# A change to a kernel

A Trainium2 kernel in Tile for eight cores. Each change is traced through the code before it is run; then its result is given, and at the end why.

## The inputs

From the reference program:

~~~python
kernel_name = 'mk_prb_d1_jaxref_r4_d640e3'
~~~

The reference program's inputs, by name, type and shape, before any split over the cores:

~~~text
L0_attn_hidden_states: bfloat16 [16, 512, 256]
L0_attn_up_w: bfloat16 [512, 256]
L0_attn_gate_w: bfloat16 [512, 256]
L0_attn_conv_w: bfloat16 [512, 4]
L0_attn_conv_b: bfloat16 [512]
L0_attn_q_w: bfloat16 [64, 512]
L0_attn_k_w: bfloat16 [64, 512]
L0_attn_g_w: bfloat16 [64, 512]
L0_attn_g_b: bfloat16 [64]
L0_attn_tau_w: bfloat16 [64, 512]
L0_attn_tau_b: bfloat16 [64]
L0_attn_ig_w1: bfloat16 [16, 512]
L0_attn_ig_w2: bfloat16 [512, 16]
L0_attn_ig_b2: bfloat16 [512]
L0_attn_residual_weight: bfloat16 [512]
L0_attn_norm_weight: bfloat16 [512]
L0_attn_down_w: bfloat16 [256, 512]
L0_ffn_w1_w: bfloat16 [1024, 256]
L0_ffn_w1_s: bfloat16 [1024]
L0_ffn_w2_w: bfloat16 [1024, 256]
L0_ffn_w2_s: bfloat16 [1024]
L0_ffn_h1_w: bfloat16 [1024, 1024]
L0_ffn_h1_s: bfloat16 [1024]
L0_ffn_h2_w: bfloat16 [1024, 1024]
L0_ffn_h2_s: bfloat16 [1024]
L0_ffn_w3_w: bfloat16 [256, 1024]
L0_ffn_w3_s: bfloat16 [256]
~~~

## The kernel

This version passes the check below.

~~~python
import numpy as np
from concourse import mybir
from concourse.bass import AP
from concourse.masks import make_identity
from concourse.libnrt import PhysicalAddress, get_dma_mask_from_physical, logical_to_physical_core_id
BF = mybir.dt.bfloat16
F = mybir.dt.float32
U8 = mybir.dt.uint8
AF = mybir.ActivationFunctionType
OP = mybir.AluOpType
ALL8 = ("core_a", "core_b", "hbm")
def input_shard_spec():
    return {
        "L0_attn_hidden_states": (ALL8, None, None),
        "L0_ffn_w1_w": (ALL8, None),
        "L0_ffn_w2_w": (ALL8, None),
        "L0_ffn_h1_w": (ALL8, None),
        "L0_ffn_h2_w": (ALL8, None),
        "L0_ffn_w3_w": (None, ALL8),
    }
NARM = 512
LEVELS_FINE = (16, 8, 4, 2, 1)
def _masks():
    m = np.zeros((128, 6, 32), np.uint8)
    j = np.arange(32)[:, None]
    i = np.arange(32)[None, :]
    for n, h in enumerate(LEVELS_FINE):
        ok = (j // (2 * h) == i // (2 * h)) & (j % (2 * h) < h) & (i % (2 * h) >= h)
        m[:, n, :] = np.tile(ok, (4, 1))
    m[:, 5, :] = np.tile(j == i, (4, 1))
    return m
def kernel(tc, ins, outs):
    nc = tc.nc
    V, G, S, T = nc.vector, nc.gpsimd, nc.scalar, nc.tensor
    A = lambda n: ins["L0_attn_" + n]
    W = lambda n: ins["L0_ffn_" + n]
    import contextlib
    with contextlib.ExitStack() as es:
        p = es.enter_context(tc.sbuf_pool(name="main", bufs=1))
        wk = es.enter_context(tc.sbuf_pool(name="work", bufs=2))
        pp = es.enter_context(tc.psum_pool(name="psum", bufs=1))
        def mm():
            return pp.tile([128, 512], F, tag="mm", bufs=6, name="mm")
        def tp(shape, dt):
            return pp.tile(shape, dt, tag="tp", bufs=2, name="tp")
        EN = mybir.EngineType
        es.enter_context(tc.manual_schedule(engines={EN.Activation, EN.DVE, EN.PE, EN.Pool, EN.SP}))
        ident = p.tile([128, 128], BF, name="ident")
        x_sb = p.tile([128, 8, 256], BF, name="x_sb")
        xv = A("hidden_states").rearrange("b (t p) d -> p b t d", p=128)
        w12 = p.tile([128, 2, 256], BF, name="w12")
        qkgt = p.tile([128, 2, 512], BF, name="qkgt", tag="sh2")
        upw = p.tile([128, 4, 256], BF, name="upw", tag="sh0")
        ig1w = p.tile([16, 512], BF, name="ig1w")
        ig2w = p.tile([128, 4, 16], BF, name="ig2w")
        s3row = p.tile([128, 256], BF, name="s3row")
        cwb = p.tile([128, 4, 4], BF, name="cwb")
        msk = p.tile([128, 6, 32], U8, name="msk")
        NA, NB = 20, 30
        vrowA = p.tile([NA, 128], BF, name="vrowA")
        vrowB = p.tile([NB, 128], BF, name="vrowB")
        off, vsrc = {}, {}
        for vrow, grp in ((vrowA, (("cb", A("conv_b"), 4), ("s1", W("w1_s"), 8), ("s2", W("w2_s"), 8))),
                          (vrowB, (("sh1", W("h1_s"), 8), ("sh2", W("h2_s"), 8), ("igb", A("ig_b2"), 4),
                                   ("rw", A("residual_weight"), 4), ("nw", A("norm_weight"), 4)))):
            r0 = 0
            for nm, src, n in grp:
                off[nm] = (vrow is vrowB, r0)
                vsrc[nm] = (vrow[r0:r0 + n, :], src.rearrange("(t p) -> t p", p=128))
                r0 += n
        for nm in ("g_b", "tau_b"):
            off[nm] = (True, r0)
            vsrc[nm] = (vrowB[r0:r0 + 1, :].rearrange("o (b k) -> o b k", b=2), A(nm).rearrange("(o b k) -> o b k", o=1, b=1).to_broadcast([1, 2, 64]))
            r0 += 1
        col = lambda nm, i=0: vecs[off[nm][0]][:, off[nm][1] + i:off[nm][1] + i + 1]
        Q, Q2 = nc.sync.dma_start, nc.scalar.dma_start
        Q3 = nc.gpsimd.dma_start
        QT = nc.sync.dma_start_transpose
        Q(out=x_sb[:, 0:2, :], in_=xv[:, 0, 0:2])
        Q2(out=x_sb[:, 2:4, :], in_=xv[:, 0, 2:4])
        make_identity(nc, ident[:])
        Q(out=w12[:, 0], in_=W("w1_w")[:, :])
        Q2(out=w12[:, 1], in_=W("w2_w")[:, :])
        Q(out=upw[:], in_=A("up_w").rearrange("(t p) i -> p t i", p=128))
        Q(out=x_sb[:, 4:8, :], in_=xv[:, 1])
        for k in ("s1", "s2", "cb"):
            Q3(out=vsrc[k][0], in_=vsrc[k][1])
        Q(out=cwb[:], in_=A("conv_w").rearrange("(t p) w -> p t w", p=128))
        for n, nm in enumerate(("q_w", "k_w", "g_w", "tau_w")):
            Q(out=qkgt[64 * (n % 2):64 * (n % 2) + 64, n // 2, :], in_=A(nm)[:, :])
        for k in ("sh1", "sh2", "igb", "rw", "nw", "g_b", "tau_b"):
            Q(out=vsrc[k][0], in_=vsrc[k][1])
        Q(out=s3row[:], in_=W("w3_s").rearrange("(o n) -> o n", o=1).to_broadcast([128, 256]))
        Q(out=ig1w[:], in_=A("ig_w1")[:, :])
        Q(out=ig2w[:], in_=A("ig_w2").rearrange("(t p) r -> p t r", p=128))
        Q(out=msk[:], in_=nc.inline_tensor(_masks(), name="level_masks_c")[:, :, :])
        epsc = p.tile([128, 1], F, name="epsc")
        zeros = p.tile([128, 512], BF, name="zeros", tag="ksq")
        V.memset(zeros[:], 0.0)
        V.memset(epsc[:], 1e-5)
        S.preload_act_table_set("abs_reciprocal_sqrt_and_small")
        mhalf = p.tile([128, 8], F, name="mhalf")
        V.memset(mhalf[:], -0.5)
        lnc = p.tile([128, 1], F, name="lnc")
        V.memset(lnc[:], float(8 * np.log(2.0)))
        ones1 = p.tile([128, 2], BF, name="ones1")
        V.memset(ones1[:], 1.0)
        onesf = p.tile([128, 1], F, name="onesf")
        V.memset(onesf[:], 1.0)
        xT = p.tile([128, 4, 2, 516], BF, name="xT", tag="r2")
        V.memset(xT[:, :, :, 0:4], 0.0)
        ones_bd = p.tile([128, 128], BF, name="ones_bd")
        V.memset(ones_bd[:], 0.0)
        V.memset(ones_bd[0:64, 0:64], 1.0)
        V.memset(ones_bd[64:128, 64:128], 1.0)
        igA = p.tile([128, 4, 32], BF, name="igA")
        V.memset(igA[:], 0.0)
        igB = p.tile([128, 4, 4, 32], BF, name="igB")
        V.memset(igB[:], 0.0)
        fd = p.tile([128, 2, 4, 32], BF, name="fd")
        AT = p.tile([128, 2, 4, 512], BF, name="AT")
        st = p.tile([128, 8, 6], F, name="st")
        mv = p.tile([128, 8, 2], F, name="mv")
        rstd = p.tile([128, 8], F, name="rstd")
        xn = p.tile([128, 8, 256], BF, name="xn", tag="sh8")
        xnT = p.tile([128, 2, 1024], BF, name="xnT")
        mA = p.tile([128, 2, 2, 128], BF, name="mA")
        mB = p.tile([128, 8, 128], BF, name="mB", tag="sh6")
        mC = p.tile([128, 10, 128], BF, name="mC", tag="sh7")
        eA = p.tile([128, 2, 8, 2, 128], BF, name="eA", tag="r1")
        eB = p.tile([128, 8, 8, 128], BF, name="eB", tag="r0")
        eC = p.tile([128, 8, 10, 128], BF, name="eC")
        shT = p.tile([128, 4, 2, 512], BF, name="shT")
        sg = p.tile([128, 4, 2, 512], BF, name="sg")
        hA = p.tile([128, 8, 1024], BF, name="hA")
        hB = p.tile([128, 8, 1024], BF, name="hB")
        vecs = [p.tile([128, NA], F, name="vecA"), p.tile([128, NB], F, name="vecB")]
        cw = p.tile([128, 4, 4], F, name="cw")
        gbh = p.tile([128, 5], F, name="gbh")
        def warm(n):
            ps = mm()
            for _ in range(n):
                T.matmul(ps[:], lhsT=zeros[:, 0:128], rhs=zeros[:], start=True, stop=True)
        def stat(*tiles):
            for t in tiles:
                V.bn_stats(st[:, t, :], x_sb[:, t, :])
            for t in tiles:
                V.bn_aggr(mv[:, t, :], st[:, t, :])
        def rstd_of(t0, t1):
            sl = slice(t0, t1)
            if t0 < 4:
                S.activation(rstd[:, sl], mv[:, sl, 1], AF.Abs_reciprocal_sqrt, bias=epsc[:, 0:1])
            else:
                V.tensor_scalar(rstd[:, sl], mv[:, sl, 1], 1e-5, None, op0=OP.add)
                G.tensor_tensor(rstd[:, sl], rstd[:, sl], mhalf[:, sl], op=OP.pow)
        def vec_of(i, vrow, n):
            ps = tp([128, n], BF)
            T.transpose(ps[:], vrow[:], ident[0:n, 0:n])
            V.tensor_copy(vecs[i][:], ps[:])
        def normed(b):
            for t in range(4 * b, 4 * b + 4):
                V.tensor_scalar(xn[:, t, :], x_sb[:, t, :], mv[:, t, 0:1], rstd[:, t:t + 1], op0=OP.subtract, op1=OP.mult)
        def xnT_of(b, evac):
            pss = [tp([128, 4, 128], BF) for _ in range(2)]
            for t in range(4):
                for kt in range(2):
                    T.transpose(pss[kt][:, t, :], xn[:, 4 * b + t, kt * 128:kt * 128 + 128], ident[:])
            for kt, e in enumerate(evac):
                e(xnT[:, kt, 512 * b:512 * b + 512], pss[kt][:].rearrange("p t c -> p (t c)"))
        def up(t, b, ev):
            ps = mm()
            for kt in range(2):
                T.matmul(ps[:], lhsT=upT[:, kt, t * 128:t * 128 + 128], rhs=xnT[:, kt, b * 512:b * 512 + 512], start=kt == 0, stop=kt == 1)
            ev(xT[:, t, b, 4:516], ps[:])
        def gate(t, b):
            ps = mm()
            for kt in range(2):
                T.matmul(ps[:], lhsT=gateT[:, kt, t * 128:t * 128 + 128], rhs=xnT[:, kt, b * 512:b * 512 + 512], start=kt == 0, stop=kt == 1)
            th = p.tile([128, 512], F, name="th", tag=f"th{(t + b) % 2}")
            S.activation(th[:], ps[:], AF.Tanh, scale=0.5)
            V.scalar_tensor_tensor(sg[:, t, b, :], th[:], 1.0, ps[:], op0=OP.add, op1=OP.mult)
        cvs = {}
        def conv(t, E, b0=0, b1=2, last=None):
            if t not in cvs:
                cvs[t] = wk.tile([128, 2, 512], BF, name=f"c0_{t}", bufs=1)
            c0 = cvs[t][:, b0:b1]
            if E is G:
                E.tensor_scalar(c0, xT[:, t, b0:b1, 1:513], cw[:, t, 0:1], col("cb", t), op0=OP.mult, op1=OP.add)
            else:
                S.activation(c0, xT[:, t, b0:b1, 1:513], AF.Identity, bias=col("cb", t), scale=cw[:, t, 0:1])
            yield
            c1 = None
            for j in range(1, 4):
                if c1 is None or (j == 3 and last):
                    E = last if j == 3 and last else E
                    c1 = p.tile([128, b1 - b0, 512], BF, name="c1", tag="th0" if E is V else "th1")
                E.tensor_scalar(c1[:], xT[:, t, b0:b1, 1 + j:513 + j], cw[:, t, j:j + 1], 0.0, op0=OP.mult, op1=OP.add)
                yield
                E.tensor_tensor(c0, c0, c1[:], op=OP.add)
                yield
        def conv_silu(t):
            S.activation(shT[:, t], cvs[t][:], AF.Silu)
        def l1_mm(b, m):
            pa, pb = mm(), mm()
            for w, ps in ((0, pa), (1, pb)):
                for kt in range(2):
                    T.matmul(ps[:], lhsT=eA[:, w, m, kt, :], rhs=xnT[:, kt, b * 512:b * 512 + 512], start=kt == 0, stop=kt == 1)
            return b, m, pa, pb
        def l1_out(b, m, pa, pb):
            sil = wk.tile([128, 512], BF, name="sil", bufs=3)
            S.activation(sil[:], pa[:], AF.Silu, scale=col("s1", m))
            V.scalar_tensor_tensor(hA[:, m, b * 512:b * 512 + 512], pb[:], col("s2", m), sil[:], op0=OP.mult, op1=OP.mult)
        def l1(b, m):
            l1_out(*l1_mm(b, m))
        def take(gen, n):
            for _ in range(n):
                if next(gen, 0) == 0:
                    return
        def shares(*pairs):
            with tc.collective(replica_groups=[list(range(8))], shared_outs=[e[:] for e, _ in pairs], sems=len(pairs)) as cc:
                for sem, (e, m) in zip(cc.sems, pairs):
                    n = cc.remote_dma_broadcast_einops(e[:], m[:], remote_sem=sem, repeat="R p f g -> S p R f g")
                    cc.wait_inc(sem, n, acquire=[e[:]])
        warm(6)
        pss = [tp([128, 2, 128], BF) for _ in range(2)]
        for n in range(4):
            T.transpose(pss[n // 2][:, n % 2, :], w12[:, n // 2, (n % 2) * 128:(n % 2) * 128 + 128], ident[:])
        stat(0, 1)
        rstd_of(0, 2)
        stat(2, 3)
        for n in range(2):
            S.copy(mA[:, n], pss[n][:])
        shares((eA[:, 0], mA[:, 0]), (eA[:, 1], mA[:, 1]))
        G.memset(fd[:], 0.0)
        for b in range(2):
            base = AT[:, b, 0, 0:128]
            (ps_, pn_), (is_, in_) = base.ap
            G.memset(AP(base.tensor, base.offset, [(ps_, pn_), (640, 4), (is_, in_)]), 0.0)
        QT(mB[:], W("h1_w")[:, :])
        QT(mC[:, 0:8], W("h2_w")[:, :])
        QT(mC[:, 8:10].rearrange("p (o a) c -> p o (a c)", o=1), W("w3_w")[:, :])
        wT = p.tile([128, 2, 512], BF, name="wT")
        for a in range(2):
            QT(wT[:, a].rearrange("p (c f) -> p c f", f=128), qkgt[:, a, :])
        rstd_of(2, 4)
        upT = p.tile([128, 2, 512], BF, name="upT")
        for a, copy in ((0, S.copy), (1, V.tensor_copy)):
            ps = pp.tile([128, 4, 128], BF, tag="mm", bufs=6, name="mm")
            for c_i in range(4):
                T.transpose(ps[:, c_i, :], upw[:, c_i, a * 128:a * 128 + 128], ident[:])
            if a:
                normed(0)
            copy(upT[:, a], ps[:].rearrange("p c d -> p (c d)"))
        xnT_of(0, (V.tensor_copy, S.copy))
        stat(4, 5, 6, 7)
        rstd_of(4, 8)
        up(2, 0, S.copy)
        up(0, 0, S.copy)
        up(1, 0, S.copy)
        up(3, 0, V.tensor_copy)
        S.preload_act_table_set("silu_and_others")
        vec_of(0, vrowA, NA)
        V.tensor_copy(cw[:], cwb[:])
        normed(1)
        l1(0, 0)
        second = l1_mm(0, 1)
        xnT_of(1, (V.tensor_copy, V.tensor_copy))
        third = l1_mm(0, 2)
        l1_out(*second)
        cA0, cA1, cB, cC = conv(2, G, 0, 1), conv(2, G, 1, 2), conv(0, V), conv(1, V)
        cD, cE = conv(3, G, 1, 2), conv(3, V, 0, 1, last=G)
        take(cA0, 7)
        up(2, 1, V.tensor_copy)
        up(0, 1, S.copy)
        take(cA1, 4)
        l1_out(*third)
        take(cB, 1)
        up(1, 1, S.copy)
        up(3, 1, S.copy)
        take(cB, 2)
        l1(0, 3)
        take(cB, 1)
        V.tensor_mul(mC[:, 8:10].rearrange("p a c -> p (a c)"), mC[:, 8:10].rearrange("p a c -> p (a c)"), s3row[:])
        shares((eB, mB), (eC, mC))
        gateT = p.tile([128, 2, 512], BF, name="gateT")
        downR = p.tile([128, 4, 256], BF, name="downR", tag="sh5")
        QT(gateT[:], A("gate_w")[:, :])
        QT(downR[:], A("down_w")[:, :])
        take(cA1, 3)
        l1(0, 4)
        take(cB, 1)
        l1(0, 5)
        take(cB, 1)
        take(cC, 1)
        l1(0, 6)
        take(cB, 1)
        l1(0, 7)
        take(cC, 1)
        take(cD, 7)
        for m in range(8):
            l1(1, m)
            if m < 5:
                take(cC, 1)
            if m == 1:
                conv_silu(0)
            if m == 2:
                V.tensor_copy(igB[:, :, :, 0:16], ig2w[:].unsqueeze(2).to_broadcast([128, 4, 4, 16]))
            if m == 4:
                ps = tp([128, 4, 16], BF)
                for c_i in range(4):
                    T.transpose(ps[:, c_i, :], ig1w[:, c_i * 128:c_i * 128 + 128], ident[0:16, 0:16])
                S.copy(igA[:, :, 0:16], ps[:])
                take(cE, 1)
            if m in (5, 6):
                take(cE, 2)
            if m == 6:
                take(cE, 2)
            if m == 5:
                conv_silu(1)
            if m == 6:
                ig2T = p.tile([128, 512], BF, name="ig2T", tag="mA")
                ps = tp([128, 4, 128], BF)
                for c_i in range(4):
                    T.transpose(ps[:, c_i, :], igB[:, c_i].rearrange("p g r -> p (g r)"), ident[:])
                S.copy(ig2T[:], ps[:].rearrange("p c d -> p (c d)"))
                vec_of(1, vrowB, NB)
        V.tensor_scalar(gbh[:, 0:1], col("tau_b"), 0.5, None, op0=OP.mult)
        V.tensor_scalar(gbh[:, 1:5], vecs[1][:, off["igb"][1]:off["igb"][1] + 4], 0.5, None, op0=OP.mult)
        conv_silu(2)
        conv_silu(3)
        S.preload_act_table(AF.Gelu)
        hC = hA
        outb = p.tile([128, 8, 256], BF, name="outb", tag="sh8")
        acc = p.tile([128, 8, 256], F, name="acc")
        queue = []
        def hidden_group(src, dst, e, snm, m, t0, t1):
            def mms(alloc=mm):
                ps = alloc()
                for k in range(8):
                    T.matmul(ps[:, 0:t1 - t0], lhsT=e[:, m, k, :], rhs=src[:, k, t0:t1], start=k == 0, stop=k == 7)
                return ps
            return mms, lambda ps: S.activation(dst[:, m, t0:t1], ps[:, 0:t1 - t0], AF.Gelu, scale=col(snm, m))
        def final_group(tt):
            def mms():
                ps = mm()
                for k in range(8):
                    T.matmul(ps[:, 0:256], lhsT=hC[:, k, tt * 128:tt * 128 + 128], rhs=eC[:, k, 8:10, :].rearrange("p a c -> p (a c)"), start=k == 0, stop=k == 7)
                return ps
            return mms, lambda ps: V.tensor_add(outb[:, tt, :], ps[:, 0:256], acc[:, tt, :])
        def last_group(tt):
            def mms():
                pss = [mm() for _ in range(2)]
                for c_i, ks in ((0, range(7)), (1, range(3)), (0, (7,)), (1, range(3, 8))):
                    for k in ks:
                        T.matmul(pss[c_i][:, 0:128], lhsT=hC[:, k, tt * 128:tt * 128 + 128], rhs=eC[:, k, 8 + c_i, :], start=k == 0, stop=k == 7)
                return pss
            def ev(pss):
                for c_i, ps in enumerate(pss):
                    sl = slice(128 * c_i, 128 * c_i + 128)
                    V.tensor_add(outb[:, tt, sl], ps[:, 0:128], acc[:, tt, sl])
            return mms, ev
        early = [p.tile([128, 8, 2, 256], BF, name=f"early{i}", tag=f"r{1 + i}") for i in range(2)]
        late = p.tile([128, 8, 4, 256], BF, name="late", tag="r0")
        ov = outs[0].rearrange("(r b) (t p) d -> p r b t d", p=128, b=2)
        ccs = []
        ring = [list(range(8))]
        def stores(src, t0):
            for n in range(src.shape[2]):
                tt = t0 + n
                nc.sync.dma_start(out=ov[:, :, tt // 4, tt % 4, :], in_=src[:, :, n, :])
        def send_early(i):
            if not ccs:
                ccs.append(es.enter_context(contextlib.ExitStack()))
                ccs.append(ccs[0].enter_context(tc.collective(replica_groups=ring, shared_outs=[e[:] for e in early], sems=2)))
            cc, dst = ccs[1], early[i][:]
            n = cc.remote_dma_broadcast_einops(dst, outb[:, 2 * i:2 * i + 2, :], remote_sem=cc.sems[i], repeat="R p f g -> S p R f g")
            cc.wait_inc(cc.sems[i], n, acquire=[dst])
            if i == 1:
                ccs[0].close()
            stores(dst, 2 * i)
        def open_late():
            ccs.append(es.enter_context(tc.collective(replica_groups=ring, shared_outs=[late[:]], sems=5)))
        def to_root(cc, arrived, dst, src, last):
            for arm in tc.SwitchCoreId([EN.Pool], n=NARM):
                first = arm.logical - arm.logical % 8
                cores = [logical_to_physical_core_id(first + r, arm.node_id_4) for r in range(8)]
                masks = [get_dma_mask_from_physical(c, cores[0]) for c in cores]
                r = arm.logical % 8
                root = PhysicalAddress.from_phys(cores[0])
                if r or not last:
                    cc.remote_dma(dst[:, r], src, remote_sem=arrived[last * r // 4], local_sem=cc.sems[4], pid=root.pnc, routing_id=root.rid, dma_engine_mask=masks[r])
                if last:
                    cc.wait_inc(cc.sems[4], (3 if r else 2) * masks[r].bit_count(), acquire_for_writing=[outb[:, 4:8, :]])
                if r == 0:
                    for n, (r0, r1) in enumerate(((1, 4), (4, 8)) if last else ((0, 8),)):
                        cc.wait_inc(arrived[n], sum(m.bit_count() for m in masks[r0:r1]), acquire=[dst[:, r0:r1]])
        def send_late(i, t0, t1):
            cc = ccs[2]
            to_root(cc, cc.sems[i:4], late[:, :, t0 - 4:t1 - 4, :], outb[:, t0:t1, :], int(i == 2))
        def root_stores():
            for arm in tc.SwitchCoreId([EN.SP], n=NARM):
                if arm.logical % 8 == 0:
                    stores(late[:, :, 0:3], 4)
                    nc.sync.dma_start(out=ov[:, 0, 1, 3, :], in_=outb[:, 7, :])
                    for r0, r1 in ((1, 4), (4, 8)):
                        nc.sync.dma_start(out=ov[:, r0:r1, 1, 3, :], in_=late[:, r0:r1, 3, :])
        def sender(group, fn, *a):
            mms, ev = group
            def ev2(ps):
                ev(ps)
                fn(*a)
            return mms, ev2
        def h1g(b, m):
            return hidden_group(hA, hB, eB, "sh1", m, 512 * b, 512 * b + 512)
        def h2g(m, t0, t1):
            return hidden_group(hB, hC, eC, "sh2", m, t0, t1)
        queue += [h1g(0, m) for m in range(8)] + [h1g(1, m) for m in range(4)] + [h2g(m, 0, 512) for m in range(8)]
        queue += [h1g(1, m) for m in range(4, 8)]
        queue += [final_group(0), sender(final_group(1), send_early, 0), final_group(2), sender(final_group(3), send_early, 1)]
        queue += [h2g(m, 512, 768) for m in range(8)] + [h2g(0, 768, 896)]
        queue += [final_group(4), sender(final_group(5), send_late, 0, 4, 6)]
        queue += [h2g(m, 768, 896) for m in range(1, 8)] + [h2g(0, 896, 1024)]
        queue += [sender(final_group(6), send_late, 1, 6, 7)]
        queue += [h2g(m, 896, 1024) for m in range(1, 8)]
        queue += [sender(last_group(7), send_late, 2, 7, 8)]
        held = []
        def ffn(n=1, hold=False, **how):
            for _ in range(min(n, len(queue))):
                mms, ev = queue.pop(0)
                ps = mms(**how)
                held.append((ev, ps))
                if not hold:
                    release()
        def release():
            while held:
                ev, ps = held.pop(0)
                ev(ps)
        vtok = p.tile([128, 8, 512], BF, name="vtok")
        vT = p.tile([128, 4, 2, 512], BF, name="vT", tag="vx")
        z = wk.tile([128, 512], BF, name="z")
        def z_all():
            ps = tp([128, 512], F)
            for kt in range(4):
                for j in range(4):
                    T.matmul(ps[32 * j:32 * j + 32, :], lhsT=igA[:, kt, :], rhs=xT[:, kt, j // 2, 4:516], start=kt == 0, stop=kt == 3, tile_position=(0, 32 * j))
            V.tensor_copy(z[:], ps[:])
        def value(*pair):
            banks = [mm() for _ in range(4)]
            for j in range(4):
                sl = slice(32 * j, 32 * j + 32)
                T.matmul(banks[j][:], lhsT=ig2T[sl, pair[j % 2] * 128:pair[j % 2] * 128 + 128], rhs=z[sl, :], start=True, stop=True, tile_position=(32 * j, 0))
            for j, i in ((0, 0), (2, 0), (1, 1), (3, 1)):
                t, b = pair[i], j // 2
                th = p.tile([128, 512], F, name="th", tag=f"th{b}")
                S.activation(th[:], banks[j][:], AF.Tanh, bias=gbh[:, 1 + t:2 + t], scale=0.5)
                V.scalar_tensor_tensor(vT[:, t, b, :], th[:], 1.0, xT[:, t, b, 4:516], op0=OP.add, op1=OP.mult)
            for t in pair:
                vtok_of(t)
        def vtok_of(t):
            for b in range(2):
                QT(vtok[:, 4 * b:4 * b + 4, t * 128:t * 128 + 128], vT[:, t, b, :])
        tau = p.tile([128, 512], F, name="tau", tag="sh0")
        u = p.tile([128, 512], F, name="u", tag="sh1")
        g = p.tile([128, 512], F, name="g", tag="sh3")
        lg = p.tile([128, 512], F, name="lg", tag="sh6")
        gt = p.tile([128, 512], F, name="gt", tag="sh4")
        c = p.tile([128, 512], F, name="c", tag="sh2")
        kf = p.tile([128, 512], F, name="kf", tag="sh7")
        nn = p.tile([128, 512], F, name="nn")
        ksq = p.tile([128, 512], BF, name="ksq", tag="ksq")
        qs = p.tile([128, 512], BF, name="qs")
        kn = p.tile([128, 512], BF, name="kn")
        def proj(n):
            ps = mm()
            for kt in (0, 1, 3, 2):
                for b in range(2):
                    T.matmul(ps[64 * b:64 * b + 64, :], lhsT=wT[:, n // 2, kt * 128 + (n % 2) * 64:kt * 128 + (n % 2) * 64 + 64],
                             rhs=shT[:, kt, b, :], start=kt == 0, stop=kt == 2)
            return ps
        ffn(3, hold=True)
        pk = proj(1)
        pt = proj(3)
        release()
        V.tensor_copy(kf[:], pk[:])
        S.square(ksq[:], pk[:])
        S.activation(tau[:], pt[:], AF.Tanh, bias=gbh[:, 0:1], scale=0.5)
        S.preload_act_table(AF.Softplus)
        pg = proj(2)
        S.activation(g[:], pg[:], AF.Softplus, bias=col("g_b"))
        S.preload_act_table_set("natural_log_exp_and_others")
        pn = tp([128, 512], F)
        T.matmul(pn[:], lhsT=ones_bd[:], rhs=ksq[:], start=True, stop=True)
        pq = proj(0)
        V.tensor_scalar(tau[:], tau[:], 0.5, 0.5, op0=OP.mult, op1=OP.add)
        V.tensor_scalar(nn[:], pn[:], 1e-24, None, op0=OP.max)
        z_all()
        V.tensor_scalar(qs[:], pq[:], 0.5 * 64 ** -0.5, None, op0=OP.mult)
        V.tensor_mul(gt[:], g[:], tau[:])
        V.tensor_tensor_scan(c[:], onesf[:].to_broadcast([128, 512]), gt[:], 0.0, op0=OP.mult, op1=OP.add)
        V.tensor_scalar(lg[:], g[:], 2.0 ** -63, None, op0=OP.max)
        nref = p.tile([128, 3], F, name="nref")
        cr = c[:].rearrange("p (n w) -> p n w", w=128)
        V.tensor_scalar(nref[:], cr[:, 0:3, 127], -1.0, None, op0=OP.mult)
        V.tensor_scalar(u[:], pg[:], col("g_b"), None, op0=OP.add)
        S.activation(nn[:], nn[:], AF.Ln, scale=65536.0)
        S.activation(lg[:], lg[:], AF.Ln)
        ffn(6, hold=True)
        ffn(1, hold=True, alloc=lambda: tp([128, 512], F))
        V.tensor_tensor(lg[:], lg[:], u[:], op=OP.min)
        V.tensor_mul(lg[:], lg[:], tau[:])
        V.scalar_tensor_tensor(lg[:], nn[:], -0.5, lg[:], op0=OP.mult, op1=OP.add)
        FINE = (64, 32, 16, 8, 4, 2, 1)
        X = {}
        xt_ = p.tile([128, 2, 512], BF, name="x_big")
        X[256], X[128] = xt_[:, 0], xt_[:, 1]
        dd, dpair, xpair = {}, {}, {}
        for i in range(0, 7, 2):
            n = min(2, 7 - i)
            dt_ = wk.tile([128, n, 512], mybir.dt.float16, name=f"d{i}", tag=f"c0_{i // 2}", bufs=1)
            xt_ = p.tile([128, n, 512], BF, name=f"x{i}", **({"tag": ("upT", None, "x2", None, "wT")[i]} if i < 6 else {}))
            for k in range(n):
                dd[FINE[i + k]], X[FINE[i + k]] = dt_[:, k], xt_[:, k]
            dpair[i], xpair[i] = dt_, xt_
        def split(a, h):
            return a.rearrange("p (n two h) -> p n two h", two=2, h=h)
        def diff(h, E):
            cv, dv = split(c[:], h), split(dd[h], h)
            ref = cv[:, :, 0, h - 1:h].to_broadcast([128, 256 // h, h])
            E.tensor_tensor(dv[:, :, 0, :], cv[:, :, 0, :], ref, op=OP.subtract)
            E.tensor_tensor(dv[:, :, 1, :], ref, cv[:, :, 1, :], op=OP.subtract)
        for h in (16, 8, 4, 2, 1):
            diff(h, G)
        for h in (64, 32):
            diff(h, V)
        pos = lambda h, n, r: (X[h][:, 2 * h * n:2 * h * n + h], X[h][:, 2 * h * n + h:2 * h * n + 2 * h], nref[:, r:r + 1], cr[:, r, 127:128])
        for h, n, r in ((256, 0, 1), (128, 0, 0), (128, 1, 2)):
            k_, q_, nr, rf = pos(h, n, r)
            o = 2 * h * n
            S.activation(k_, c[:, o:o + h], AF.Exp, bias=nr)
            S.activation(q_, c[:, o + h:o + 2 * h], AF.Exp, bias=rf, scale=-1.0)
        S.activation(lg[:], lg[:], AF.Exp, bias=lnc[:, 0:1])
        V.tensor_mul(kn[:], kf[:], lg[:])
        S.activation(xpair[2][:], dpair[2][:], AF.Exp)
        S.activation(xpair[0][:], dpair[0][:], AF.Exp)
        S.activation(xpair[4][:], dpair[4][:], AF.Exp)
        S.activation(xpair[6][:], dpair[6][:], AF.Exp)
        S.preload_act_table(AF.Gelu)
        def scale_x(h, E=V):
            xv_ = split(X[h], h)
            E.tensor_mul(xv_[:, :, 0, :], xv_[:, :, 0, :], split(kn[:], h)[:, :, 0, :])
            E.tensor_mul(xv_[:, :, 1, :], xv_[:, :, 1, :], split(qs[:], h)[:, :, 1, :])
        def lv():
            return [mm() for _ in range(2)]
        def score256():
            ps = lv()
            x_ = X[256]
            for J in range(2):
                for b in range(2):
                    T.matmul(ps[b][:, J * 256:J * 256 + 256], lhsT=x_[64 * b:64 * b + 64, J * 128:J * 128 + 128], rhs=x_[64 * b:64 * b + 64, 256:512], start=True, stop=True)
            for b in range(2):
                V.tensor_copy(AT[:, b, 0:2, 256:512], ps[b][:].rearrange("p (j i) -> p j i", j=2))
        def score128():
            ps = lv()
            x_ = X[128]
            for n in range(2):
                for b in range(2):
                    T.matmul(ps[b][:, n * 128:n * 128 + 128], lhsT=x_[64 * b:64 * b + 64, n * 256:n * 256 + 128],
                             rhs=x_[64 * b:64 * b + 64, n * 256 + 128:n * 256 + 256], start=True, stop=True)
            for b in range(2):
                base = AT[:, b, 0, 128:256]
                (ps_, pn_), (is_, in_) = base.ap
                V.tensor_copy(AP(base.tensor, base.offset, [(ps_, pn_), (1280, 2), (is_, in_)]), ps[b][:, 0:256].rearrange("p (j i) -> p j i", j=2))
        def dview(p0, p1, c0, w, b):
            base = AT[p0:p1, b, 0, c0:c0 + w]
            (ps_, pn_), (is_, in_) = base.ap
            return AP(base.tensor, base.offset, [(ps_, pn_), (640, 4), (is_, in_)])
        def fine(ps, o, L, R):
            for n in range(16):
                for b in range(2):
                    sl = slice(64 * b, 64 * b + 64)
                    po = 32 * (n % 4)
                    T.matmul(ps[b][po:po + 32, o + (n // 4) * 32:o + (n // 4) * 32 + 32], lhsT=L[sl, n * 32:n * 32 + 32],
                             rhs=R[sl, n * 32:n * 32 + 32], start=True, stop=True, tile_position=(64 * b, po))
        def fine_out(ps, o, n):
            for b in range(2):
                V.copy_predicated(fd[:, b], msk[:, n:n + 1, :].to_broadcast([128, 4, 32]),
                                  ps[b][:, o:o + 128].rearrange("p (j i) -> p j i", j=4))
        def score_mid():
            ps = lv()
            for n in range(4):
                for b in range(2):
                    sl = slice(64 * b, 64 * b + 64)
                    T.matmul(ps[b][0:64, n * 64:n * 64 + 64], lhsT=X[64][sl, n * 128:n * 128 + 64], rhs=X[64][sl, n * 128 + 64:n * 128 + 128], start=True, stop=True)
            for n in range(8):
                for b in range(2):
                    sl = slice(64 * b, 64 * b + 64)
                    po = 64 * (n % 2)
                    T.matmul(ps[b][po:po + 32, 256 + (n // 2) * 32:256 + (n // 2) * 32 + 32], lhsT=X[32][sl, n * 64:n * 64 + 32],
                             rhs=X[32][sl, n * 64 + 32:n * 64 + 64], start=True, stop=True, tile_position=(64 * b, po))
            fine(ps, 384, X[16], X[16])
            for b in range(2):
                copy = (V.tensor_copy, S.copy)[b]
                copy(dview(0, 64, 64, 64, b), ps[b][0:64, 0:256].rearrange("p (j i) -> p j i", j=4))
                for gq in range(2):
                    copy(dview(64 * gq, 64 * gq + 32, 64 * gq + 32, 32, b), ps[b][64 * gq:64 * gq + 32, 256:384].rearrange("p (j i) -> p j i", j=4))
            fine_out(ps, 384, 0)
        def score_fine():
            ps = lv()
            for n, h in enumerate((8, 4, 2, 1)):
                fine(ps, 128 * n, X[h], X[h])
            for n in range(4):
                fine_out(ps, 128 * n, n + 1)
        def score_diag():
            ps = lv()
            fine(ps, 0, kn, qs)
            fine_out(ps, 0, 5)
            for gq in range(4):
                for b in range(2):
                    V.tensor_copy(dview(32 * gq, 32 * gq + 32, 32 * gq, 32, b), fd[32 * gq:32 * gq + 32, b])
        xg = p.tile([128, 4, 2, 512], BF, name="xg", tag="vx")
        rms = p.tile([128, 8], F, name="rms")
        downT = p.tile([128, 4, 256], BF, name="downT", tag="nn")
        xsqs = {}
        def down_weights():
            for c_i in range(4):
                V.tensor_scalar(downT[:, c_i, :], downR[:, c_i, :], col("nw", c_i), None, op0=OP.mult)
        def attend(b, t):
            ps = mm()
            for J in range(4):
                T.matmul(ps[:, J * 128:512], lhsT=vtok[:, 4 * b + J, t * 128:t * 128 + 128], rhs=AT[:, b, J, J * 128:512], start=J == 0, stop=J == 3)
            og = wk.tile([128, 512], BF, name="og")
            V.scalar_tensor_tensor(og[:], shT[:, t, b, :], col("rw", t), ps[:], op0=OP.mult, op1=OP.add)
            V.tensor_mul(xg[:, t, b, :], og[:], sg[:, t, b, :])
            xsqs[b, t] = wk.tile([128, 512], BF, name=f"xsq{t}", bufs=1)
            V.tensor_mul(xsqs[b, t][:], xg[:, t, b, :], xg[:, t, b, :])
        def rms_of(b):
            ps = tp([128, 4], F)
            for tt in range(4):
                for t in range(4):
                    T.matmul(ps[:, tt:tt + 1], lhsT=xsqs[b, t][:, tt * 128:tt * 128 + 128], rhs=ones1[:, 0:1], start=t == 0, stop=t == 3)
            sl = slice(4 * b, 4 * b + 4)
            V.tensor_scalar(rms[:, sl], ps[:], 1.0 / 512, 4e-5, op0=OP.mult, op1=OP.add)
            G.tensor_tensor(rms[:, sl], rms[:, sl], mhalf[:, 0:4], op=OP.pow)
        def down(b, tt):
            ps = tp([128, 256], F)
            for t in range(4):
                T.matmul(ps[:], lhsT=xg[:, t, b, tt * 128:tt * 128 + 128], rhs=downT[:, t, :], start=t == 0, stop=t == 3)
            i = 4 * b + tt
            V.scalar_tensor_tensor(acc[:, i, :], ps[:], rms[:, i:i + 1], x_sb[:, i, :], op0=OP.mult, op1=OP.add)
        scale_x(256)
        scale_x(128)
        release()
        score256()
        score128()
        for h in (64, 32, 16):
            scale_x(h)
        ffn()
        value(0, 1)
        ffn()
        score_mid()
        ffn()
        for h in (8, 4, 2, 1):
            scale_x(h, G)
        value(2, 3)
        ffn()
        score_fine()
        ffn()
        score_diag()
        gate(0, 0)
        ffn()
        gate(1, 0)
        ffn()
        attend(0, 0)
        gate(2, 0)
        ffn()
        attend(0, 1)
        gate(3, 0)
        down_weights()
        ffn()
        attend(0, 2)
        attend(0, 3)
        ffn()
        gate(0, 1)
        ffn(2)
        rms_of(0)
        ffn(2)
        for tt in range(4):
            down(0, tt)
            if tt == 1:
                ffn()
        ffn()
        for t in range(4):
            attend(1, t)
            if t < 3:
                gate(t + 1, 1)
            ffn()
        ffn(2)
        rms_of(1)
        open_late()
        ffn()
        for tt in range(4):
            down(1, tt)
            ffn()
        ffn(99)
        root_stores()
~~~

## The check

Each version is built for the chip and then run in the instruction-level simulator with its race detector on. The run must end, and the outputs must be finite and agree with the reference within bounds. A version can fail by a data race, a semaphore race, a deadlock, NaN or inf, wrong values, a read of memory that it has not written, or a refusal by the build. The simulator fills memory that was never written with NaN and refuses most reads of bytes that still belong to an earlier tile. Tile gives a tile its slot at its first write; tiles of one tag take their slots in the order in which the code first writes them, while other ready work may be reordered; a deadlock over slots is found when the kernel is built.

## Change 1, to the kernel above

~~~diff
--- before.py
+++ after.py
@@ -650,6 +650,7 @@
         scale_x(256)
         scale_x(128)
         release()
+        ffn()
         score256()
         score128()
         for h in (64, 32, 16):
~~~

### Trace

1. The diff has one hunk. It adds one `ffn()` after `release()` and before `score256()`. It pops one more entry of `queue`: one more turn of the "mm" PSUM tag (6 banks), eight matmuls, one Gelu evacuation. It moves every later pop one entry forward against the rest of the code. No shape, pool tag or semaphore line is edited.

2. Queue numbering from the `queue +=` lines: 0-7 are `h1g(0, m)`; 8-11 `h1g(1, 0..3)`; 12-19 `h2g(m, 0, 512)`; 20-23 `h1g(1, 4..7)`; 24 `final_group(0)`; 25 `final_group(1)` with `send_early, 0`; 26 `final_group(2)`; 27 `final_group(3)` with `send_early, 1`; 28-35 `h2g(m, 512, 768)`; 36 `h2g(0, 768, 896)`; 37 `final_group(4)`; 38 `final_group(5)` with `send_late, 0`; and so on to 55, `last_group(7)`.

3. Pops before the added line: `ffn(3, hold=True)` takes 0-2, `ffn(6, hold=True)` takes 3-8, and the single `alloc=lambda: tp(...)` takes 9. The added call therefore takes 10, `h1g(1, 2)`.

4. Is the added group itself safe? `release()` just before it evacuates the seven held tiles, six of "mm" and one of "tp", so a bank is given back before the new one is needed. Its source `hA[:, k, 512:1024]` was written by `l1(1, m)` for all eight m, and `eB` was acquired by `cc.wait_inc(..., acquire=[e[:]])`. It writes `hB[:, 2, 512:1024]`, first read by entries from 28 on. Its function is Gelu, after `S.preload_act_table(AF.Gelu)`. `score256` then asks for two banks of six. This place closes.

5. Does the in-place reuse `hC = hA` survive the shift? Entries 12-19 overwrite columns 0:512, which only 0-7 read as source. Entries 28 on overwrite 512:1024, read by 8-11 and 20-23. The order within the queue is unchanged, so this holds.

6. What do the later entries need from outside the queue? `final_group` evacuates with `V.tensor_add(outb[:, tt, :], ps[:, 0:256], acc[:, tt, :])`. The only writer of `acc` is `down`: `V.scalar_tensor_tensor(acc[:, i, :], ps[:], rms[:, i:i + 1], x_sb[:, i, :], ...)`, i = 4*b + tt. So entry 24 must come after `down(0, 0)`.

7. Pops by hand, before the change: after `scale_x` 10; after `value(0, 1)` 11; `score_mid` 12; `value(2, 3)` 13; `score_fine` 14; `gate(0, 0)` 15; `gate(1, 0)` 16; `gate(2, 0)` 17; `down_weights` 18; `attend(0, 3)` 19; `gate(0, 1)` then `ffn(2)` 20, 21; `rms_of(0)` then `ffn(2)` 22, 23; in the `down(0, tt)` loop at `tt == 1`, 24. There `acc[:, 0]` is already written.

8. After the change each of these is one higher. The `ffn(2)` after `gate(0, 1)` takes 21, 22. The `ffn(2)` after `rms_of(0)` takes 23 and 24. Entry 24 is `final_group(0)`, and no `down` has been called yet. So the code emits `V.tensor_add(outb[:, 0, :], ps[:, 0:256], acc[:, 0, :])` with no earlier write to any byte of `acc`.

9. Could scheduling put `down(0, 0)` first? `tc.manual_schedule` names all five engines, and both instructions are on VectorE. The add is traced first, so the later write of `acc[:, 0]` is a write after a read; no dependency can turn it round. `acc = p.tile([128, 8, 256], F, name="acc")` has a tag of its own in a pool with `bufs=1`, with no memset or DMA into it, so no older value lies under that name.

10. The remaining finals: entry 25 now falls at `tt == 1`, after `down(0, 1)`, so `acc[:, 1]` is written. Entries 26 and 27 follow all of `down(0, ·)`. Entry 37 falls after `down(1, 3)`, so `acc[:, 4]` exists. `send_late` needs `ccs[2]`; entry 38 runs in `ffn(99)`, after `open_late()`, and `send_early(1)` at 27 precedes it. Only entry 24 breaks.

11. Weighing: the fault is certain on every schedule: VectorE reads `acc[:, 0, :]` before its first write. The bytes would be NaN and would flow to `outb[:, 0]`, but the read of never-written memory is met first, whether at the build, where the tile has no slot yet, or in the run. Forecast: failure by a read of unwritten memory; NaN in an output is the nearest alternative.

Verdict before the run: it reads memory that it has not written, or goes out of bounds (chance of passing: 3 in 100).

### Result

The version read memory that it had not written, or went out of bounds.

~~~text
concourse.bass_interp.WorkerFailure: Worker process crashed during simulation: 1 (exit code 1), 2 (exit code 1), 3 (exit code 1), 4 (exit code 1), 5 (exit code 1), 6 (exit code 1), 7 (exit code 1), 8 (exit code 1)
Worker 1 raised RuntimeError: Attempt to read data for sbuf tensor acc_556 (id: 82) accessed memory that's uninitialized
(The other workers' errors are in this exception's `raised`, and on stderr.)
~~~

## Trying a fix

Step 8 found this. The message's sbuf tensor `acc_556` is the tile `acc`: entry 24, `final_group(0)`, reads `acc[:, 0, :]` in the `ffn(2)` after `rms_of(0)`, before `down(0, 0)`. A repair must hold entry 24 back until that write; popping one entry there does so and keeps the added early group.

~~~diff
--- before.py
+++ after.py
@@ -685,5 +685,5 @@
         ffn(2)
         rms_of(0)
-        ffn(2)
+        ffn()
         for tt in range(4):
             down(0, tt)
~~~

The call after `rms_of(0)` now takes only entry 23, so entry 24 falls at `tt == 1`, after `down(0, 0)` has written `acc[:, 0]`. From there every pop stands where the passing kernel has it, collectives included. Of entries 10 to 22 all but 21 still run earlier, and they read only `hA`, `hB`, `eB`, `eC` and `vecs`, all ready. The remaining risk is a wait cycle over the six "mm" banks, which is small because each group from entry 10 on is evacuated at once. Chance of passing: 95 in 100.

The patched version passed the check.

The run confirms the forecast: with one pop after `rms_of(0)`, entry 24 waits until `tt == 1`, and no second fault shows; the patched version was not run on a chip. The patch cures the fault. It gives up the one-entry lead from entry 24 on, while entries 10 to 20 and 22 keep theirs. The code shows another place: dropping the `ffn()` after `attend(0, 3)` gives the pop back sooner and ends the lead at entry 19; that version was not run.

## Why change 1 failed

The rule is that VectorE may not read an SBUF byte before it has been written, and the check's message reports such a read. In the passing kernel nothing but the count of pops protected `final_group(0)`: its entry was popped at `if tt == 1`, with one `down` to spare.

By the code a chip is harmed too (not run): `outb[:, 0]` adds leftover bytes instead of the attention result and residual, and `send_early` broadcasts it.

The trace in hindsight. Step 8 decided it: its count puts entry 24 before any `down`. Recounting all pops gives the same numbers, including 25 at `tt == 1` and 37 after `down(1, 3)`.

The result settles the place left open in step 11: every worker crashed during simulation, so the build did not refuse the unwritten tile. NaN reaching `outb` stayed unseen, because the read itself was stopped. The patched version supports the closures in steps 4 and 5, as it keeps the added `ffn()`. No step rested on left-out lines.

To carry over. When a call that pops from a shared work queue is added, recount every later pop, and check that each entry reading a buffer written outside the queue, here `acc`, is still popped after that write.
